# A change to a kernel

A Trainium2 kernel in raw Bass. Each change is traced through the code before it is run; then its result is given, and at the end why.

## The inputs

From the reference program:

~~~python
kernel_name = 'mk_metaformer_d1_conv_nchw512_r4_1ee51f'
~~~

The reference program's inputs, by name, type and shape:

~~~text
x: float32 [16, 128, 16, 16]
L0_conv_w_pw1: float32 [256, 128]
L0_conv_w_pw2: float32 [128, 256]
L0_conv_star_scale: float32 [1]
L0_conv_star_bias: float32 [1]
L0_conv_rw_fc1_w: float32 [64, 128, 1, 1]
L0_conv_rw_fc1_b: float32 [64]
L0_conv_rw_conv_w: float32 [64, 64, 1, 1]
L0_conv_rw_conv_b: float32 [64]
L0_conv_rw_fc2_w: float32 [1024, 64, 1, 1]
L0_conv_rw_fc2_b: float32 [1024]
L0_conv_sp_fc1_w: float32 [64, 128, 3, 3]
L0_conv_sp_fc1_b: float32 [64]
L0_conv_sp_fc2_w: float32 [1024, 64, 3, 3]
L0_conv_sp_fc2_b: float32 [1024]
L0_conv_complex_weights: float32 [16, 9, 4, 2]
L0_conv_spatial_weights: float32 [16, 16, 4]
L0_ffn_gate_w: float32 [8, 128]
L0_ffn_w1: float32 [8, 384, 128]
L0_ffn_w3: float32 [8, 384, 128]
L0_ffn_w2: float32 [8, 128, 384]
~~~

## The kernel

This version passes the check below. Parts that the changes do not touch are left out, as marked.

~~~python
from contextlib import ExitStack
import numpy as np
import concourse.bass as bass
from concourse import mybir
ALU = mybir.AluOpType
ACT = mybir.ActivationFunctionType
AX = mybir.AxisListType
F32 = mybir.dt.float32
F32R = mybir.dt.float32r
I32 = mybir.dt.int32
U32 = mybir.dt.uint32
F16 = mybir.dt.float16
ds = bass.ds
P = 128
DIM = 128
MED = 2 * DIM
NF = 4
SIZE = 16
FS = SIZE // 2 + 1
PIX = SIZE * SIZE
BATCH = 16
PAIRS = BATCH // 2
HALF = 64
TAPS = 9
PAD = SIZE + 2
NTOK = BATCH * PIX
TILES = NTOK // P
E = 8
HID = 384
HC = HID // P
SLOT_TILES = 2 * TILES + E
RUN_TILES = (2 * NTOK + E * (P - 1)) // P
BUFS = 8
AHEAD = 5
X_CHUNKS = (0, 1, 3, 5, PAIRS)
GROUPS = 4
GCOLS = 2 * TILES // GROUPS
EARLY = 4 * (PAIRS - 3)
LN_C_EPS = 1e-6
LN_T_EPS = 1e-5
def fourier_tables():
# ... lines 42 to 46 left out
    def at(ky, kx):
        return (ky % SIZE) * FS + kx
# ... lines 49 to 78 left out
    return (forward.transpose(1, 0, 2).astype(np.float32), inverse.transpose(1, 0, 2).astype(np.float32),
            np.ascontiguousarray(sel.astype(np.float32)))
def wait_done(eng, sem, count):
    if isinstance(count, int) and count <= 0:
        return
    eng.wait_ge(sem, count)
def wait_apart(eng, sem, count):
    if not isinstance(count, int):
        count = eng.to_reg(count)
        eng.wait_ge(sem, 1)
    wait_done(eng, sem, count)
def pair_loop(eng, step):
    step(0, 0)
    step(1, 1)
    with eng.Fori(1, PAIRS // 2 - 1) as n:
        for u in range(2):
            step(n * 2 + u, u)
    step(PAIRS - 2, 0)
    step(PAIRS - 1, 1)
def filter_loop(eng, step):
    for i in range(3):
        step(i, i % 2)
    with eng.Fori(1, PAIRS // 2 - 1) as n:
        for k in range(2):
            step(n * 2 + 1 + k, 1 - k)
    step(PAIRS - 1, 1)
def tile_loop(eng, step):
    for b in range(BUFS):
        step(b, b)
    with eng.Fori(1, SLOT_TILES // BUFS - 1) as n:
        for b in range(BUFS):
            step(n * BUFS + b, b)
    for b in range(RUN_TILES - (SLOT_TILES - BUFS)):
        step(SLOT_TILES - BUFS + b, b)
def first(i):
    return isinstance(i, int) and i == 0
def last(i, n):
    return isinstance(i, int) and i == n - 1
def deferred(i):
    return isinstance(i, int) and i >= PAIRS - 2
def flat(ap):
    return ap.rearrange("p a n -> p (a n)")
def metaformer(nc, io):
    with ExitStack() as ctx:
        def sb(name, shape, dt=F32):
            return ctx.enter_context(nc.sbuf_tensor(name, shape, dt))
        tn_dram = nc.dram_tensor("tn_dram", (NTOK, DIM), F32).ap()
        r_dram = nc.dram_tensor("r_dram", (2, 2, NF, PAIRS * 4 * P), F32).ap()
        y_dram = nc.dram_tensor("y_dram", (2 * NTOK + SLOT_TILES * P, DIM), F32).ap()
        ident = sb("ident", [P, P])
# ... lines 129 to 150 left out
        T = sb("T", [P, TILES, DIM])
# ... lines 152 to 155 left out
        tile_experts = sb("tile_experts", [1, SLOT_TILES // BUFS], I32)
# ... lines 157 to 160 left out
        xn = sb("xn", [P, 2, 4, DIM])
        xp = sb("xp", [P, 2, 2, PAD, PAD])
        xc = sb("xc", [P, 2, 512])
        s_all = sb("s_all", [P, PAIRS, SIZE, SIZE])
# ... lines 165 to 175 left out
        RS = sb("RS", [P, 2, 2, PAIRS, P], F32R)
# ... lines 177 to 182 left out
        with nc.sbuf_tensor("shared", [P, 7680], F32) as shared:
            pass
        sb("shared_low", [P, 7680 - E * HID])
        w3_hi = sb("w3_hi", [P, E * HID], F32R)
        rw2 = sb("rw2", [P, NF * MED])
        with nc.sbuf_tensor("star", [P, 2, PAIRS, 512], F32) as star, nc.sbuf_tensor("buf", [P, 8, 512], F32) as buf:
            pass
        w_lo = sb("w_lo", [P, 8192], F32R)
        nident = sb("nident", [P, P], F32R)
        xgt_hl = sb("xgt_hl", [P, 2, 2, P], F32R)
        relu_x, sq_x = buf[:, 0:2, :], buf[:, 2:4, :]
        fold = [[buf[:, 4 + 2 * u + e, :] for e in range(2)] for u in range(2)]
        vt_c = [[buf[:, 2 * u + m, :] for m in range(2)] for u in range(2)]
        tnt = [buf[:, 4, :], buf[:, 5, :]]
        sp2 = shared[:, 0:5 * NF * MED].rearrange("p (t n) -> p t n", t=5)
        sel, sel_b = spec[:, 0, PAIRS - 2:PAIRS, :], spec[0:SIZE * FS - P, 1, PAIRS - 2:PAIRS, :]
        def area(tensor, first_col):
            at = [first_col]
            def take(n):
                a = tensor[:, at[0]:at[0] + n]
                at[0] += n
                assert at[0] <= tensor.shape[1]
                return a
            return take
# ... lines 207 to 215 left out
        w2s = q(HC * E * DIM).rearrange("p (c n) -> p c n", c=HC)
# ... lines 217 to 234 left out
        hb = area(shared[:, :].bitcast(F16), 0)
        oh_s = [hb(P * GCOLS).rearrange("p (s n) -> p s n", n=GCOLS) for _ in range(2)]
        oh_j, oh_id = ([hb(SLOT_TILES * GCOLS).rearrange("p (j n) -> p j n", n=GCOLS) for _ in range(2)]
                       for _ in range(2))
        ff = area(shared[:, :], 0)
        xg, yo = ([ff(P) for _ in range(BUFS)] for _ in range(2))
        xgt = [[xgt_hl[:, u, h] for h in range(2)] for u in range(2)]
        silu, hid, hidt = ([ff(HID), ff(HID)] for _ in range(3))
        w1_hl = (RS[:].rearrange("p c g b m -> p (c g b m)")[:, 0:E * HID], w_lo[:, 0:E * HID])
        w3_hl = (w3_hi[:, :], w_lo[:, E * HID:2 * E * HID])
        w_chunks = [(n, c) for n in range(2) for c in range(E * HID // 512)]
        cc = area(star_area, 0)
        ya, yb = ([cc(512) for _ in range(PAIRS)] for _ in range(2))
        bank = [ctx.enter_context(nc.psum_tensor(f"bank{n}", [P, 512], F32)) for n in range(8)]
        ps_tr, ps_r, ps_pw, ps_x, ps_conv = bank[0], bank[1], bank[2:4], bank[4:6], bank[6:8]
        ps_w, ps_v, ps_y = bank[0:3], (bank[3:5], bank[5:7]), bank[7]
        ps_tot, ps_rank, ps_idx = bank[0], bank[1], bank[2]
        ps_lo = bank[3:7]
        p_x, p_y, p_h1, p_h3, p_ht = bank[0], bank[1], bank[2:4], bank[4:6], bank[6:8]
        S = {n: ctx.enter_context(nc.semaphore(n)) for n in (
            "ident_in consts_in tab_in x_in0 x_in1 x_in2 x_in3 route_in w1_in w3_in w2_in w_hi w_lo pad_zero coef_zero mhalf_set coef_ps "
            "coef_hi coef_lo coef_in a_stats a_aggr a_eps a_rstd a_norm a_tr a_xc a_xp a_pw a_conv a_rw1 a_relu_s "
            "a_relu_r a_rw2 a_rsum a_rows a_relu a_sq a_star a_fold a_dft a_spec r_cols r_full r_taps r_mm "
            "r_log r_max r_sub r_exp r_sum r_rec r_norm r_tr r_hi r_lo r_out0 r_out1 r_rows b_w b_sw b_p b_cross b_u b_y "
            "b_vt b_vts b_w2 b_t b_stats b_aggr b_eps b_rstd b_norm b_tn0 b_tn1 b_tr b_tnt "
# ... lines 260 to 262 left out
        S.update({f"{n}{b}": ctx.enter_context(nc.semaphore(f"{n}{b}")) for n in ("g_x", "y_out") for b in range(BUFS)})
        S.update({f"c_in{i}": ctx.enter_context(nc.semaphore(f"c_in{i}")) for i in range(PAIRS)})
        def star_at(j, i):
            return flat(star[:, j, ds(i, 1), :])
        def spec_at(lo, hi, e, i):
            return flat(spec[lo:hi, e, ds(i, 1), :])
        def tokens(i):
            return T[:, ds(i * 4, 4), :]
        CONSTS = 16 * 8
# ... lines 272 to 313 left out
            def store_tn(i, u):
                sp.wait_ge(S["b_norm"], i + 1)
                sp.dma_start(tn_dram[ds(i * (4 * P), 4 * P), :].rearrange("(p q) d -> p q d", p=P),
                             xn[:, u, :, :]).then_inc(S[f"b_tn{u}"], 16)
# ... lines 318 to 337 left out
        def _(pool):
# ... lines 339 to 344 left out
            def inv_std(aggr, added, done, eps, i, u):
                wait_apart(pool, S[aggr], i + 1)
                pool.tensor_scalar(var_eps[:, u, :], mv[:, u, :, 1], eps, None, ALU.add).then_inc(S[added], 1)
                wait_apart(pool, S[added], i + 1)
                pool.tensor_tensor(rstd[:, u, :], var_eps[:, u, :], mhalf[:, :], ALU.pow).then_inc(S[done], 1)
            def fold_rows(i, u):
                pool.wait_ge(S["a_star"], i * 2 + 2)
                wait_done(pool, S["a_dft"], i * 2 - 2)
                pool.tensor_tensor(fold[u][0], star_at(0, i), star_at(1, i), ALU.add).then_inc(S["a_fold"], 1)
                pool.tensor_tensor(fold[u][1], star_at(0, i), star_at(1, i), ALU.subtract)\
                    .then_inc(S["a_fold"], 1)
            def phase_a(i, u):
                if not deferred(i):
                    fold_rows(i, u)
                    inv_std("a_aggr", "a_eps", "a_rstd", LN_C_EPS, i + 2, u)
                if last(i, PAIRS):
                    fold_rows(PAIRS - 2, 0)
# ... lines 362 to 397 left out
            def spatial(i, u):
                for j in range(2):
                    pool.wait_ge(S["b_sw"], i * 2 + j + 1)
                    wait_done(pool, S["b_vt"], i * 2 - 2)
                    pool.tensor_tensor(u_c[u][j], star_at(j, i), sw_c[j], ALU.mult).then_inc(S["b_u"], 1)
            def spectral(i, u):
                for e in range(2):
                    pool.wait_ge(S["b_cross"], i * 2 + e + 1)
                    wait_done(pool, S["b_vt"], i * 2 - 2)
                    pool.tensor_tensor(y_c[u][e], prod[e], cross[e], ALU.add).then_inc(S["b_y"], 1)
            def phase_b(i, u):
                if not last(i, PAIRS):
                    spatial(i + 1, 1 - u)
                if not first(i):
                    inv_std("b_aggr", "b_eps", "b_rstd", LN_T_EPS, i - 1, 1 - u)
                if not last(i, PAIRS):
                    spectral(i + 1, 1 - u)
# ... lines 415 to 420 left out
            def gather(j):
                wait_done(pool, S["f_tr"], j - BUFS + 1)
                pool.indirect_dma_start(xg[j % BUFS], None, tn_dram, bass.IndirectOffsetOnAxis(
                    ap=idx_gather[:, j:j + 1], axis=0)).then_inc(S[f"g_x{j % BUFS}"], 16)
            def scatter(j):
                pool.wait_ge(S["f_ys"], j + 1)
                pool.indirect_dma_start(y_dram, bass.IndirectOffsetOnAxis(ap=idx_scatter[:, j:j + 1], axis=0),
                                        yo[j % BUFS], None).then_inc(S[f"y_out{j % BUFS}"], 16)
            pool.wait_ge(S["g_idx"], 1)
            for j in range(AHEAD):
                gather(j)
            for j in range(RUN_TILES):
                if j + AHEAD < RUN_TILES:
                    gather(j + AHEAD)
                if j == 2:
                    pool.wait_ge(S["s_idx"], 1)
                if j >= 2:
                    scatter(j - 2)
            for j in range(RUN_TILES - 2, RUN_TILES):
                scatter(j)
            for i in range(PAIRS):
                pool.wait_ge(S["c_weighed"], i + 1)
                tiles = T[:, 4 * i:4 * i + 4, :].rearrange("p t d -> p (t d)")
                pool.tensor_tensor(tiles, tiles, ya[i], ALU.add).then_inc(S["c_sum"], 1)
        @block.scalar
        def _(act):
            act.dma_start(ident[:, :], io["ident"]).then_inc(S["ident_in"], 16)
            act.dma_start(rw1[:, :], io["rw1"]).then_inc(S["consts_in"], 16)
            act.dma_start(star_sb[:, :], io["star_sb"].partition_broadcast(P)).then_inc(S["consts_in"], 16)
# ... lines 450 to 456 left out
            def image(i, u):
                act.wait_ge(S["a_tr"], i + 1)
                wait_done(act, S["a_rw1"], i - 1)
                act.activation(xc[:, u, :], ps_tr[:, :], ACT.Copy).then_inc(S["a_xc"], 1)
                wait_done(act, S["a_conv"], i - 1)
                act.activation(xp[:, u, :, 1:SIZE + 1, 1:SIZE + 1],
                               ps_tr[:, :].rearrange("p (g a b) -> p g a b", g=2, a=SIZE), ACT.Copy)\
                    .then_inc(S["a_xp"], 1)
            def star_relu(i):
                for j in range(2):
                    act.wait_ge(S["a_pw"], i * 2 + j + 1)
                    wait_done(act, S["a_sq"], i * 2 + j - 1)
                    act.activation(relu_x[:, j, :], ps_pw[j][:, :], ACT.Relu).then_inc(S["a_relu"], 1)
            def star_square(i):
                for j in range(2):
                    act.wait_ge(S["a_relu"], i * 2 + j + 1)
                    wait_done(act, S["a_star"], i * 2 + j - 1)
                    act.activation(sq_x[:, j, :], relu_x[:, j, :], ACT.Square).then_inc(S["a_sq"], 1)
            def phase_a(i, u):
# ... lines 476 to 489 left out
                act.activation(r2[:, :], ps_r[:, 0:PIX], ACT.Relu, bias=route1_b[:, 2:3],
                               accum_out=rsum[:, ds(i, 1)]).then_inc(S["a_rsum"], 1)
            act.wait_ge(S["pad_zero"], 1)
            image(0, 0)
# ... lines 494 to 496 left out
            act.activation(coef_hl[:, 0, 0:4 * P], ps_x[0][0:NF, :], ACT.Copy).then_inc(S["coef_hi"], 1)
            act.activation(coef_hl[:, 0, 4 * P:4 * P + PIX], sw_rows[:, :], ACT.Copy).then_inc(S["coef_hi"], 1)
            act.wait_ge(S["r_sub"], 1)
            lg_flat = lg[:].rearrange("p s f c b -> p (s f c b)")
# ... lines 501 to 506 left out
            def spatial(i):
                for j in range(2):
                    act.wait_ge(S["b_w"], i * 6 + j + 1)
                    wait_done(act, S["b_u"], i * 2 + j - 1)
                    act.activation(sw_c[j], ps_w[j][:, :], ACT.Copy).then_inc(S["b_sw"], 1)
            def branch_copy(i, u, m):
                act.wait_ge(S["b_vt"], i * 2 + m + 1)
                wait_done(act, S["b_w2"], i - 1)
                act.activation(vt_c[u][m], ps_v[u][m][:, :], ACT.Copy).then_inc(S["b_vts"], 1)
            def gate_copy(i, u):
                act.wait_ge(S["b_tr"], i + 1)
                wait_done(act, S["b_gate"], i - 1)
                act.activation(tnt[u], ps_v[1 - u][0][:, :], ACT.Copy).then_inc(S["b_tnt"], 1)
            def phase_b(i, u):
                if not last(i, PAIRS):
                    spatial(i + 1)
                branch_copy(i, u, 0)
                if not isinstance(i, int) or 2 <= i < PAIRS - 1:
                    gate_copy(i - 2, u)
                branch_copy(i, u, 1)
            spatial(0)
            filter_loop(act, phase_b)
            def weight_high(n):
                act.wait_ge(S[("w1_in", "w3_in")[n]], 16)
                act.wait_ge(S["b_w"], 6 * PAIRS)
                if n == 1:
                    act.wait_ge(S["b_vt"], 2 * PAIRS)
                act.activation((w1_hl, w3_hl)[n][0], (w1s, w3s)[n], ACT.Copy).then_inc(S["w_hi"], 1)
            def weight_low(k):
                n, c = w_chunks[k]
                act.wait_ge(S["w_dif"], k + 1)
                act.activation((w1_hl, w3_hl)[n][1][:, c * 512:(c + 1) * 512], ps_lo[k % 4][:, :], ACT.Copy)\
                    .then_inc(S["w_lo"], 1)
            act.activation(nident[:, :], ident[:, :], ACT.Copy, scale=-1.0).then_inc(S["w_neg"], 1)
            weight_high(0)
            gate_copy(PAIRS - 3, 1)
# ... lines 543 to 545 left out
            for k in range(4):
                weight_low(k)
            act.wait_ge(S["q_ready"], 1)
            act.activation(q_exp, q_diff, ACT.Exp).then_inc(S["q_exp_done"], 1)
            for k in range(4, len(w_chunks)):
                weight_low(k)
            def x_high(j, u):
                act.wait_ge(S["f_tr"], j + 1)
                wait_done(act, S["f_h"], j - 1)
                act.activation(xgt[u][0], p_x[:, 0:P], ACT.Copy).then_inc(S["f_xh"], 1)
            def hidden_copy(j, u):
                act.wait_ge(S["f_ht"], j + 1)
                wait_done(act, S["f_y"], j - 1)
                act.activation(hidt[u], p_ht[u][:, 0:HID], ACT.Copy).then_inc(S["f_hts"], 1)
            def step(j, u):
                if not last(j, RUN_TILES):
                    x_high(j + 1, 1 - u)
                act.wait_ge(S["f_h"], j + 1)
                wait_done(act, S["f_act"], j - 1)
                act.activation(silu[u], p_h1[u][:, 0:HID], ACT.Silu).then_inc(S["f_silu"], 1)
                if not first(j):
                    hidden_copy(j - 1, 1 - u)
            x_high(0, 0)
            tile_loop(act, lambda j, b: step(j, b % 2))
            hidden_copy(RUN_TILES - 1, (RUN_TILES - 1) % 2)
            def weigh(i):
                act.wait_ge(S[f"c_in{i}"], 32)
                for t in range(4):
                    cols = slice(t * DIM, (t + 1) * DIM)
                    op = act.activation(ya[i][:, cols], ya[i][:, cols], ACT.Copy,
                                        scale=mix[:, 0, 4 * i + t:4 * i + t + 1])
                op.then_inc(S["c_weighed"], 1)
# ... lines 578 to 587 left out
        def _(pe):
            pe.wait_ge(S["ident_in"], 16)
            def transposes(i, u):
                pe.wait_ge(S["a_norm"], i + 1)
                wait_done(pe, S["a_xp"], i)
                for t in range(4):
                    mm = pe.transpose(ps_tr[:, t * P:(t + 1) * P], xn[:, u, t, :], ident[:, :])
                mm.then_inc(S["a_tr"], 1)
            def star_matmul(i, u):
                pe.wait_ge(S["a_xc"], i + 1)
                for j in range(2):
                    wait_done(pe, S["a_relu"], i * 2 + j - 1)
                    for g in range(2):
                        mm = pe.matmul(ps_pw[j][:, g * MED:(g + 1) * MED],
                                       xc[:, u, (2 * g + j) * P:(2 * g + j + 1) * P], wp1[:, :], start=True, stop=True)
                    mm.then_inc(S["a_pw"], 1)
            def forward(i, u):
                for e in range(2):
                    pe.wait_ge(S["a_fold"], i * 2 + e + 1)
                    wait_done(pe, S["a_spec"], i * 2 + e - 1)
                    pe.matmul(ps_x[e][:, :], fwd[:, e, :], fold[u][e], start=True, stop=True).then_inc(S["a_dft"], 1)
            def phase_a(i, u):
# ... lines 610 to 615 left out
                for t in range(TAPS):
                    for g in range(2):
                        mm = pe.matmul(ps_conv[u][HALF * g:HALF * g + HALF, 0:PIX], sp1[:, t, :],
                                       xp[:, u, g, t // 3:t // 3 + SIZE, t % 3:t % 3 + SIZE],
                                       start=(t == 0), stop=(t == TAPS - 1))
                mm.then_inc(S["a_conv"], 1)
                wait_done(pe, S["a_rsum"], i)
                for g in range(2):
# ... lines 624 to 668 left out
            def filters(i, order):
                free = ((("b_cross", i * 2 - 1),), (("b_p", i * 2),), (("b_cross", i * 2),),
                        (("b_sw", i * 2 + 1),), (("b_sw", i * 2 + 2),), (("b_p", i * 2 + 1),))
                for n in order:
                    for name, count in free[n]:
                        wait_done(pe, S[name], count)
                    pe.matmul(ps_w[n % 3][:, :], coef[:, ring[n], :],
                              RS[:, :, :, ds(i, 1), :].rearrange("r c g b m -> r g c (b m)"), start=True, stop=True)\
                        .then_inc(S["b_w"], 1)
# ... lines 678 to 697 left out
            def project(i, u):
                pe.wait_ge(S["b_vts"], i * 2 + 2)
                wait_done(pe, S["b_t"], i)
                for t in range(4):
                    for m in range(2):
                        mm = pe.matmul(ps_y[:, t * P:(t + 1) * P], vt_c[u][m][:, t * P:(t + 1) * P], wp2[:, m, :],
                                       start=(m == 0), stop=(m == 1))
                mm.then_inc(S["b_w2"], 1)
            def turn_tokens(i, u):
                pe.wait_ge(S["b_norm"], i + 1)
                wait_done(pe, S["b_vts"], min(2 * PAIRS, i * 2 + 4) if isinstance(i, int) else i * 2 + 4)
                for t in range(4):
                    mm = pe.transpose(ps_v[1 - u][0][:, t * P:(t + 1) * P], xn[:, u, t, :], ident[:, :])
                mm.then_inc(S["b_tr"], 1)
            def gating(i, u):
                pe.wait_ge(S["b_tnt"], i + 1)
                for t in range(4):
                    mm = pe.matmul(ps_v[1 - u][1][:, t * P:(t + 1) * P], tnt[u][:, t * P:(t + 1) * P], gate[:, :],
                                   start=True, stop=True)
                mm.then_inc(S["b_gate"], 1)
            def phase_b(i, u):
                lagging = not isinstance(i, int) or 2 <= i < PAIRS - 1
# ... lines 720 to 741 left out
            def weight_rest(k):
                n, c = w_chunks[k]
                cols = slice(c * 512, (c + 1) * 512)
                pe.wait_ge(S["w_hi"], n + 1)
                wait_done(pe, S["w_lo"], k - 3)
                pe.matmul(ps_lo[k % 4][:, :], ident[:, :], (w1s, w3s)[n][:, cols], start=True, stop=False)
                pe.matmul(ps_lo[k % 4][:, :], nident[:, :], (w1_hl, w3_hl)[n][0][:, cols], start=False, stop=True)\
                    .then_inc(S["w_dif"], 1)
# ... lines 750 to 760 left out
            for g in range(GROUPS):
                pe.wait_ge(S["q_oh_ready"], g + 1)
                for n in range(GCOLS):
                    mm = pe.matmul(ps_idx[:, g * SLOT_TILES:(g + 1) * SLOT_TILES], oh_s[g % 2][:, :, n],
                                   oh_id[g % 2][:, :, n], start=(n == 0), stop=(n == GCOLS - 1))
                mm.then_inc(S["q_oh_used"], 1)
            def transpose_x(j, b):
                pe.wait_ge(S[f"g_x{b}"], (j - b) * (16 // BUFS) + 16)
                wait_done(pe, S["f_xt"], j)
                pe.transpose(p_x[:, 0:P], xg[b], ident[:, :]).then_inc(S["f_tr"], 1)
            def turn(j, u):
                pe.wait_ge(S["f_act"], j + 1)
                wait_done(pe, S["f_hts"], j - 1)
                for c in range(HC):
                    mm = pe.transpose(p_ht[u][:, c * P:(c + 1) * P], hid[u][:, c * P:(c + 1) * P], ident[:, :])
                mm.then_inc(S["f_ht"], 1)
            def down(j, u, e):
                pe.wait_ge(S["f_hts"], j + 1)
                wait_done(pe, S["f_ys"], j)
                for c in range(HC):
                    mm = pe.matmul(p_y[:, 0:DIM], hidt[u][:, c * P:(c + 1) * P], w2s[:, c, ds(e * DIM, DIM)],
                                   start=(c == 0), stop=(c == HC - 1))
                mm.then_inc(S["f_y"], 1)
            def step(j, b):
                u = b % 2
                if not last(j, RUN_TILES):
                    transpose_x(j + 1, (b + 1) % BUFS)
                if b == 0:
                    word = pe.snap(word_reg, min_val=0, max_val=E ** (BUFS + 2) - 1)
                    held[:] = [(word // E ** k) % E for k in range(BUFS + 2)]
                cols = ds(held[b] * HID, HID)
                pe.wait_ge(S["f_xt"], j + 1)
                wait_done(pe, S["f_act"], j - 1)
                for n, (xs, ws) in enumerate(((0, 0), (0, 1), (1, 0))):
                    for psum, w_hl in ((p_h1[u], w1_hl), (p_h3[u], w3_hl)):
                        mm = pe.matmul(psum[:, 0:HID], xgt[u][xs], w_hl[ws][:, cols], start=(n == 0), stop=(n == 2))
                mm.then_inc(S["f_h"], 1)
                if b == 2 and (not isinstance(j, int) or j + BUFS < RUN_TILES):
                    pe.reg_load(word_reg, tile_experts[0:1, ds((j - b) // BUFS + 1, 1)])
                if not first(j):
                    turn(j - 1, 1 - u)
                if not isinstance(j, int) or j >= 2:
                    down(j - 2, u, held[b - 2])
            held = []
            word_reg = pe.alloc_register("tile_experts_word")
            transpose_x(0, 0)
            pe.wait_ge(S["w_hi"], 2)
            pe.wait_ge(S["w_lo"], len(w_chunks))
            pe.wait_ge(S["w2_in"], 16)
            pe.wait_ge(S["q_tables"], 1)
            pe.reg_load(word_reg, tile_experts[0:1, 0:1])
            tile_loop(pe, step)
            turn(RUN_TILES - 1, (RUN_TILES - 1) % 2)
            for j in range(RUN_TILES - 2, RUN_TILES):
                down(j, j % 2, held[j % BUFS])
        @block.vector
        def _(dve):
            def stats(ph, i, u):
                for t in range(4):
                    op = dve.bn_stats(st6[:, u, t, :], flat(T[:, ds(i * 4 + t, 1), :]))
                op.then_inc(S[ph + "_stats"], 1)
                wait_apart(dve, S[ph + "_stats"], i + 1)
                for t in range(4):
                    op = dve.bn_aggr(mv[:, u, t, :], st6[:, u, t, :])
                op.then_inc(S[ph + "_aggr"], 1)
            def normalise(ph, i, u):
                dve.wait_ge(S[ph + "_rstd"], i + 1)
                for t in range(4):
                    op = dve.tensor_scalar(xn[:, u, t, :], flat(T[:, ds(i * 4 + t, 1), :]), mv[:, u, t, 0:1],
                                           rstd[:, u, t:t + 1], ALU.subtract, ALU.mult)
                op.then_inc(S[ph + "_norm"], 1)
            def star_scale(i):
                for j in range(2):
                    dve.wait_ge(S["a_sq"], i * 2 + j + 1)
                    dve.tensor_scalar(star_at(j, i), sq_x[:, j, :], star_s, star_b, ALU.mult, ALU.add)\
                        .then_inc(S["a_star"], 1)
            def spectrum_copy(i):
                for e in range(2):
                    dve.wait_ge(S["a_dft"], i * 2 + e + 1)
                    dve.tensor_copy(spec_at(0, P, e, i), ps_x[e][:, :]).then_inc(S["a_spec"], 1)
# ... lines 841 to 866 left out
            dve.wait_ge(S["a_rows"], PAIRS)
            dve.tensor_tensor(rows[:, 0], rows[:, 1], s_all[:, :, :, SIZE - 1], ALU.subtract).then_inc(S["r_cols"], 1)
            dve.tensor_tensor(rows[:, 2], rows[:, 1], s_all[:, :, :, 0], ALU.subtract).then_inc(S["r_cols"], 1)
            dve.wait_ge(S["r_cols"], 2)
# ... lines 871 to 919 left out
            def filter_products(i, e):
                n_p, n_s = (2, 3) if e == 0 else (4, 5)
                dve.wait_ge(S["b_w"], i * 6 + n_p + 1)
                wait_done(dve, S["b_y"], i * 2 + e - 1)
                dve.tensor_tensor(prod[e], spec_at(0, P, e, i), ps_w[n_p % 3][:, :], ALU.mult)\
                    .then_inc(S["b_p"], 1)
                dve.wait_ge(S["b_w"], i * 6 + n_s + 1)
                dve.tensor_tensor(cross[e][0:64], spec_at(64, P, e, i), ps_w[n_s % 3][0:64, :], ALU.mult)
                dve.tensor_tensor(cross[e][64:P], spec_at(0, 64, e, i), ps_w[n_s % 3][64:P, :], ALU.mult)\
                    .then_inc(S["b_cross"], 1)
            def residual(i, u):
                dve.wait_ge(S["b_w2"], i + 1)
                dve.tensor_tensor(tokens(i), tokens(i), ps_y[:, :].rearrange("p (t d) -> p t d", t=4), ALU.add)\
                    .then_inc(S["b_t"], 1)
                wait_apart(dve, S["b_t"], i + 1)
                stats("b", i, u)
            def normalise_tokens(i, u):
                wait_done(dve, S[f"b_tn{u}"], i * 8 - 8 * u)
                wait_done(dve, S["b_tr"], i - 1)
                normalise("b", i, u)
            def logit_copy(i, u):
                dve.wait_ge(S["b_gate"], i + 1)
                dve.tensor_copy(logits[:, ds(i * 4, 4), :],
                                ps_v[1 - u][1][:, :].rearrange("p (t e) -> p t e", t=4)[:, :, 0:E])\
                    .then_inc(S["b_logit"], 1)
            done = [0]
            def then(op):
                done[0] += 1
                op.then_inc(S["q_dve"], 1)
                dve.wait_ge(S["q_dve"], done[0])
            def by_tile(a):
                return a.rearrange("p (t e) -> p t e", e=E)
            def over_experts(a, n):
                return a.unsqueeze(2).to_broadcast([P, n, E])
            def top_two(t0, t1):
                n = t1 - t0
                def part(a):
                    return by_tile(a)[:, t0:t1]
# ... lines 958 to 994 left out
            top_two(EARLY, TILES)
            dve.tensor_tensor(q_diff, q_m[1], q_m[0], ALU.subtract).then_inc(S["q_ready"], 1)
            dve.tensor_tensor(q_cnt.bitcast(F16)[:, 0:TILES * E], q_oh[0], q_oh[1], ALU.add).then_inc(S["q_ready"], 1)
            dve.wait_ge(S["q_count"], 2)
# ... lines 999 to 1022 left out
            for g in range(GROUPS):
                u, cols = g % 2, slice(g * GCOLS, (g + 1) * GCOLS)
                wait_done(dve, S["q_oh_used"], g - 1)
                dve.tensor_tensor(oh_j[u], tile_row, q_high[:, cols].unsqueeze(1).to_broadcast(
                    [P, SLOT_TILES, GCOLS]), ALU.is_equal).then_inc(S["q_oh_tile"], 1)
                dve.tensor_tensor(oh_s[u], slot_row, q_low[:, cols].unsqueeze(1).to_broadcast(
                    [P, P, GCOLS]), ALU.is_equal)
                dve.wait_ge(S["q_oh_tile"], g + 1)
                dve.tensor_tensor(oh_id[u], oh_j[u], id_row.unsqueeze(1).to_broadcast(
                    [P, SLOT_TILES, GCOLS]), ALU.mult).then_inc(S["q_oh_ready"], 1)
            dve.wait_ge(S["q_exp_done"], 1)
            then(dve.tensor_scalar(q_den, q_exp, 1.0, None, ALU.add))
# ... lines 1035 to 1037 left out
            by_group = ps_idx[:, 0:GROUPS * SLOT_TILES]
            then(dve.scalar_tensor_tensor(out=q_ids, in0=by_group, scalar=0.0, in1=q_offset, op0=ALU.is_gt, op1=ALU.mult))
            then(dve.tensor_tensor(q_ids, q_ids, by_group, ALU.add))
            then(dve.tensor_reduce(q_v, q_ids.rearrange("p (g j) -> p j g", g=GROUPS), AX.X, ALU.add))
            then(dve.tensor_scalar(idx_tokens[:, :], q_v, -1.0, 0.0, ALU.add, ALU.max))
            dve.tensor_scalar(idx_gather[:, :], idx_tokens[:, :], NTOK - 1, None, ALU.bitwise_and).then_inc(S["g_idx"], 1)
            def x_low(j, u):
                dve.wait_ge(S["f_xh"], j + 1)
                wait_done(dve, S["f_h"], j - 1)
                dve.tensor_tensor(xgt[u][1], p_x[:, 0:P], xgt[u][0].bitcast(F32), ALU.subtract).then_inc(S["f_xt"], 1)
            def y_copy(j, b):
                dve.wait_ge(S["f_y"], j + 1)
                wait_done(dve, S[f"y_out{b}"], (j - b) * (16 // BUFS))
                dve.tensor_copy(yo[b], p_y[:, 0:DIM]).then_inc(S["f_ys"], 1)
            def step(j, b):
                u = b % 2
                if not last(j, RUN_TILES):
                    x_low(j + 1, 1 - u)
                if not isinstance(j, int) or j >= 3:
                    y_copy(j - 3, (b - 3) % BUFS)
                dve.wait_ge(S["f_silu"], j + 1)
                wait_done(dve, S["f_ht"], j - 1)
                dve.tensor_tensor(hid[u], silu[u], p_h3[u][:, 0:HID], ALU.mult).then_inc(S["f_act"], 1)
            then(dve.tensor_tensor(q_jcmp.rearrange("p (e j) -> p e j", e=E), q_jtok.rearrange("p (e j) -> p e j", e=E),
                                   q_pend.unsqueeze(2).to_broadcast([P, E, SLOT_TILES]), ALU.is_ge))
            then(dve.tensor_reduce(q_inv, q_jcmp.rearrange("p (e j) -> p j e", e=E), AX.X, ALU.add))
            then(dve.scalar_tensor_tensor(out=q_digit[0:1, :], in0=q_inv[0:1, :], scalar=float(E - 1),
                                          in1=q_power[0:1, :], op0=ALU.min, op1=ALU.mult))
            then(dve.tensor_reduce(q_wordf[0:1, :], q_digit[0:1, :].rearrange("p (n b) -> p n b", b=BUFS),
# ... lines 1067 to 1072 left out
            dve.tensor_tensor(tile_experts[0:1, 1:words], tile_experts[0:1, 1:words], q_word[0:1, 1:words],
                              ALU.bitwise_or).then_inc(S["q_tables"], 1)
            then(dve.tensor_scalar(q_inv, q_v, 0.0, None, ALU.is_equal))
            then(dve.tensor_tensor(q_inv, q_inv, q_trash, ALU.mult))
            then(dve.tensor_tensor(q_v, q_v, q_inv, ALU.add))
            dve.tensor_scalar(idx_scatter[:, :], q_v, -1.0, None, ALU.add).then_inc(S["s_idx"], 1)
            x_low(0, 0)
            tile_loop(dve, step)
            for j in range(RUN_TILES - 3, RUN_TILES):
                y_copy(j, j % BUFS)
            for i in range(PAIRS):
                dve.wait_ge(S[f"c_in{i}"], 32)
                dve.wait_ge(S["c_sum"], i + 1)
                for t in range(4):
                    tile = T[:, 4 * i + t, :]
                    op = dve.scalar_tensor_tensor(out=tile, in0=yb[i][:, t * DIM:(t + 1) * DIM],
# ... lines 1089 to 1091 left out
def layouts(x, L0_conv_w_pw1, L0_conv_w_pw2, L0_conv_star_scale, L0_conv_star_bias, L0_conv_rw_fc1_w,
# ... lines 1093 to 1099 left out
    return {
# ... lines 1101 to 1107 left out
        "route1_b": c(np.tile(np.stack([L0_conv_sp_fc1_b, L0_conv_rw_fc1_b, L0_conv_rw_conv_b], axis=1), (2, 1))),
# ... lines 1109 to 1122 left out
def kernel(**inputs):
    import concourse.bacc as bacc
    from concourse.bass_utils import run_bass_kernel_spmd
    arrays = layouts(**{k: np.asarray(a) for k, a in inputs.items()})
    nc = bacc.Bacc("TRN2", target_bir_lowering=False, num_devices=1)
    io = {k: nc.dram_tensor(f"in_{k}", a.shape, mybir.dt.from_np(a.dtype), kind="ExternalInput").ap()
          for k, a in arrays.items()}
    io["out"] = nc.dram_tensor("out", (NTOK, DIM), F32, kind="ExternalOutput").ap()
    metaformer(nc, io)
    r = run_bass_kernel_spmd(nc, [{f"in_{k}": a for k, a in arrays.items()}], core_ids=[0])
    out = r.results[0]["out"].reshape(PAIRS, P, 4, DIM).transpose(0, 2, 1, 3)
    return np.ascontiguousarray(out.reshape(BATCH, SIZE, SIZE, DIM).transpose(0, 3, 1, 2))
~~~

## The check

Each version is built for the chip and then run in the instruction-level simulator with its race detector on. The run must end, and the outputs must be finite and agree with the reference within bounds. A version can fail by a data race, a semaphore race, a deadlock, NaN or inf, wrong values, a read of memory that it has not written, or a refusal by the build. The simulator fills memory that was never written with NaN and refuses most reads of bytes that still belong to an earlier tile.

## Change 1, to the kernel above

~~~diff
--- before.py
+++ after.py
@@ -31,7 +31,9 @@
 SLOT_TILES = 2 * TILES + E
 RUN_TILES = (2 * NTOK + E * (P - 1)) // P
 BUFS = 8
-AHEAD = 5
+AHEAD = 7
+DEEP = 4
+X_LEAD, TURN_LAG, DOWN_LAG = 2, 2, 4
 X_CHUNKS = (0, 1, 3, 5, PAIRS)
 GROUPS = 4
 GCOLS = 2 * TILES // GROUPS
@@ -102,14 +104,6 @@
         for k in range(2):
             step(n * 2 + 1 + k, 1 - k)
     step(PAIRS - 1, 1)
-def tile_loop(eng, step):
-    for b in range(BUFS):
-        step(b, b)
-    with eng.Fori(1, SLOT_TILES // BUFS - 1) as n:
-        for b in range(BUFS):
-            step(n * BUFS + b, b)
-    for b in range(RUN_TILES - (SLOT_TILES - BUFS)):
-        step(SLOT_TILES - BUFS + b, b)
 def first(i):
     return isinstance(i, int) and i == 0
 def last(i, n):
@@ -189,7 +183,7 @@
             pass
         w_lo = sb("w_lo", [P, 8192], F32R)
         nident = sb("nident", [P, P], F32R)
-        xgt_hl = sb("xgt_hl", [P, 2, 2, P], F32R)
+        xgt_hl = sb("xgt_hl", [P, DEEP, 2, P], F32R)
         relu_x, sq_x = buf[:, 0:2, :], buf[:, 2:4, :]
         fold = [[buf[:, 4 + 2 * u + e, :] for e in range(2)] for u in range(2)]
         vt_c = [[buf[:, 2 * u + m, :] for m in range(2)] for u in range(2)]
@@ -238,19 +232,26 @@
                        for _ in range(2))
         ff = area(shared[:, :], 0)
         xg, yo = ([ff(P) for _ in range(BUFS)] for _ in range(2))
-        xgt = [[xgt_hl[:, u, h] for h in range(2)] for u in range(2)]
-        silu, hid, hidt = ([ff(HID), ff(HID)] for _ in range(3))
+        xgt = [[xgt_hl[:, u, h] for h in range(2)] for u in range(DEEP)]
+        xn_left = area(xn[:].rearrange("p u t d -> p (u t d)"), 0)
+        half_left = area(s_all[:].rearrange("p b h w -> p (b h w)"), 0)
+        silu = [ff(HID), ff(HID), half_left(HID), half_left(HID)]
+        hid = [ff(HID), ff(HID), xn_left(HID), xn_left(HID)]
+        hidt = [ff(HID), ff(HID), half_left(HID), half_left(HID)]
         w1_hl = (RS[:].rearrange("p c g b m -> p (c g b m)")[:, 0:E * HID], w_lo[:, 0:E * HID])
         w3_hl = (w3_hi[:, :], w_lo[:, E * HID:2 * E * HID])
         w_chunks = [(n, c) for n in range(2) for c in range(E * HID // 512)]
         cc = area(star_area, 0)
         ya, yb = ([cc(512) for _ in range(PAIRS)] for _ in range(2))
-        bank = [ctx.enter_context(nc.psum_tensor(f"bank{n}", [P, 512], F32)) for n in range(8)]
+        psum = ctx.enter_context(nc.psum_tensor("psum", [P, 8, 512], F32))
+        bank = [psum[:, n, :] for n in range(8)]
         ps_tr, ps_r, ps_pw, ps_x, ps_conv = bank[0], bank[1], bank[2:4], bank[4:6], bank[6:8]
         ps_w, ps_v, ps_y = bank[0:3], (bank[3:5], bank[5:7]), bank[7]
         ps_tot, ps_rank, ps_idx = bank[0], bank[1], bank[2]
         ps_lo = bank[3:7]
-        p_x, p_y, p_h1, p_h3, p_ht = bank[0], bank[1], bank[2:4], bank[4:6], bank[6:8]
+        p_x, p_y = ([bank[n][:, s * P:(s + 1) * P] for s in range(DEEP)] for n in range(2))
+        p_h1, p_h3 = ([bank[n + u][:, 0:HID] for u in range(3)] for n in (2, 5))
+        p_ht = [psum[:, n:n + 3, HID:512] for n in (2, 5)]
         S = {n: ctx.enter_context(nc.semaphore(n)) for n in (
             "ident_in consts_in tab_in x_in0 x_in1 x_in2 x_in3 route_in w1_in w3_in w2_in w_hi w_lo pad_zero coef_zero mhalf_set coef_ps "
             "coef_hi coef_lo coef_in a_stats a_aggr a_eps a_rstd a_norm a_tr a_xc a_xp a_pw a_conv a_rw1 a_relu_s "
@@ -429,15 +430,13 @@
             pool.wait_ge(S["g_idx"], 1)
             for j in range(AHEAD):
                 gather(j)
-            for j in range(RUN_TILES):
+            for j in range(RUN_TILES + DOWN_LAG):
                 if j + AHEAD < RUN_TILES:
                     gather(j + AHEAD)
-                if j == 2:
+                if j == DOWN_LAG:
                     pool.wait_ge(S["s_idx"], 1)
-                if j >= 2:
-                    scatter(j - 2)
-            for j in range(RUN_TILES - 2, RUN_TILES):
-                scatter(j)
+                if j >= DOWN_LAG:
+                    scatter(j - DOWN_LAG)
             for i in range(PAIRS):
                 pool.wait_ge(S["c_weighed"], i + 1)
                 tiles = T[:, 4 * i:4 * i + 4, :].rearrange("p t d -> p (t d)")
@@ -549,25 +548,28 @@
             act.activation(q_exp, q_diff, ACT.Exp).then_inc(S["q_exp_done"], 1)
             for k in range(4, len(w_chunks)):
                 weight_low(k)
-            def x_high(j, u):
+            def x_high(j):
                 act.wait_ge(S["f_tr"], j + 1)
-                wait_done(act, S["f_h"], j - 1)
-                act.activation(xgt[u][0], p_x[:, 0:P], ACT.Copy).then_inc(S["f_xh"], 1)
-            def hidden_copy(j, u):
+                wait_done(act, S["f_h"], j - DEEP + 1)
+                act.activation(xgt[j % DEEP][0], p_x[j % DEEP], ACT.Copy).then_inc(S["f_xh"], 1)
+            def gated(j):
+                act.wait_ge(S["f_h"], j + 1)
+                wait_done(act, S["f_act"], j - DEEP + 1)
+                act.activation(silu[j % DEEP], p_h1[j % 3], ACT.Silu).then_inc(S["f_silu"], 1)
+            def hidden_copy(j):
                 act.wait_ge(S["f_ht"], j + 1)
-                wait_done(act, S["f_y"], j - 1)
-                act.activation(hidt[u], p_ht[u][:, 0:HID], ACT.Copy).then_inc(S["f_hts"], 1)
-            def step(j, u):
-                if not last(j, RUN_TILES):
-                    x_high(j + 1, 1 - u)
-                act.wait_ge(S["f_h"], j + 1)
-                wait_done(act, S["f_act"], j - 1)
-                act.activation(silu[u], p_h1[u][:, 0:HID], ACT.Silu).then_inc(S["f_silu"], 1)
-                if not first(j):
-                    hidden_copy(j - 1, 1 - u)
-            x_high(0, 0)
-            tile_loop(act, lambda j, b: step(j, b % 2))
-            hidden_copy(RUN_TILES - 1, (RUN_TILES - 1) % 2)
+                wait_done(act, S["f_y"], j - DEEP + 1)
+                act.activation(hidt[j % DEEP].rearrange("p (c n) -> p c n", c=HC), p_ht[j % 2], ACT.Copy)\
+                    .then_inc(S["f_hts"], 1)
+            for j in range(X_LEAD):
+                x_high(j)
+            for j in range(RUN_TILES + TURN_LAG):
+                if j + X_LEAD < RUN_TILES:
+                    x_high(j + X_LEAD)
+                if j < RUN_TILES:
+                    gated(j)
+                if j >= TURN_LAG:
+                    hidden_copy(j - TURN_LAG)
             def weigh(i):
                 act.wait_ge(S[f"c_in{i}"], 32)
                 for t in range(4):
@@ -764,55 +766,55 @@
                     mm = pe.matmul(ps_idx[:, g * SLOT_TILES:(g + 1) * SLOT_TILES], oh_s[g % 2][:, :, n],
                                    oh_id[g % 2][:, :, n], start=(n == 0), stop=(n == GCOLS - 1))
                 mm.then_inc(S["q_oh_used"], 1)
-            def transpose_x(j, b):
-                pe.wait_ge(S[f"g_x{b}"], (j - b) * (16 // BUFS) + 16)
-                wait_done(pe, S["f_xt"], j)
-                pe.transpose(p_x[:, 0:P], xg[b], ident[:, :]).then_inc(S["f_tr"], 1)
-            def turn(j, u):
+            def transpose_x(j):
+                pe.wait_ge(S[f"g_x{j % BUFS}"], 16 * (j // BUFS + 1))
+                wait_done(pe, S["f_xt"], j - DEEP + 1)
+                pe.transpose(p_x[j % DEEP], xg[j % BUFS], ident[:, :]).then_inc(S["f_tr"], 1)
+            def turn(j):
                 pe.wait_ge(S["f_act"], j + 1)
                 wait_done(pe, S["f_hts"], j - 1)
                 for c in range(HC):
-                    mm = pe.transpose(p_ht[u][:, c * P:(c + 1) * P], hid[u][:, c * P:(c + 1) * P], ident[:, :])
+                    mm = pe.transpose(p_ht[j % 2][:, c, :], hid[j % DEEP][:, c * P:(c + 1) * P], ident[:, :])
                 mm.then_inc(S["f_ht"], 1)
-            def down(j, u, e):
+            def down(j):
                 pe.wait_ge(S["f_hts"], j + 1)
-                wait_done(pe, S["f_ys"], j)
+                wait_done(pe, S["f_ys"], j - DEEP + 1)
                 for c in range(HC):
-                    mm = pe.matmul(p_y[:, 0:DIM], hidt[u][:, c * P:(c + 1) * P], w2s[:, c, ds(e * DIM, DIM)],
+                    mm = pe.matmul(p_y[j % DEEP], hidt[j % DEEP][:, c * P:(c + 1) * P],
+                                   w2s[:, c, ds(expert.pop(j) * DIM if c == HC - 1 else expert[j] * DIM, DIM)],
                                    start=(c == 0), stop=(c == HC - 1))
                 mm.then_inc(S["f_y"], 1)
-            def step(j, b):
-                u = b % 2
-                if not last(j, RUN_TILES):
-                    transpose_x(j + 1, (b + 1) % BUFS)
-                if b == 0:
+            def hidden(j):
+                if j % BUFS == 0:
                     word = pe.snap(word_reg, min_val=0, max_val=E ** (BUFS + 2) - 1)
-                    held[:] = [(word // E ** k) % E for k in range(BUFS + 2)]
-                cols = ds(held[b] * HID, HID)
+                    expert.update({j + k: (word // E ** k) % E for k in range(BUFS)})
+                cols = ds(expert[j] * HID, HID)
                 pe.wait_ge(S["f_xt"], j + 1)
-                wait_done(pe, S["f_act"], j - 1)
+                wait_done(pe, S["f_act"], j - 2)
                 for n, (xs, ws) in enumerate(((0, 0), (0, 1), (1, 0))):
-                    for psum, w_hl in ((p_h1[u], w1_hl), (p_h3[u], w3_hl)):
-                        mm = pe.matmul(psum[:, 0:HID], xgt[u][xs], w_hl[ws][:, cols], start=(n == 0), stop=(n == 2))
+                    for h, w_hl in ((p_h1[j % 3], w1_hl), (p_h3[j % 3], w3_hl)):
+                        mm = pe.matmul(h, xgt[j % DEEP][xs], w_hl[ws][:, cols], start=(n == 0), stop=(n == 2))
                 mm.then_inc(S["f_h"], 1)
-                if b == 2 and (not isinstance(j, int) or j + BUFS < RUN_TILES):
-                    pe.reg_load(word_reg, tile_experts[0:1, ds((j - b) // BUFS + 1, 1)])
-                if not first(j):
-                    turn(j - 1, 1 - u)
-                if not isinstance(j, int) or j >= 2:
-                    down(j - 2, u, held[b - 2])
-            held = []
+                if j % BUFS == 2 and j + BUFS < RUN_TILES:
+                    pe.reg_load(word_reg, tile_experts[0:1, j // BUFS + 1:j // BUFS + 2])
+            expert = {}
             word_reg = pe.alloc_register("tile_experts_word")
-            transpose_x(0, 0)
+            for j in range(X_LEAD):
+                transpose_x(j)
             pe.wait_ge(S["w_hi"], 2)
             pe.wait_ge(S["w_lo"], len(w_chunks))
             pe.wait_ge(S["w2_in"], 16)
             pe.wait_ge(S["q_tables"], 1)
             pe.reg_load(word_reg, tile_experts[0:1, 0:1])
-            tile_loop(pe, step)
-            turn(RUN_TILES - 1, (RUN_TILES - 1) % 2)
-            for j in range(RUN_TILES - 2, RUN_TILES):
-                down(j, j % 2, held[j % BUFS])
+            for j in range(RUN_TILES + DOWN_LAG):
+                if j + X_LEAD < RUN_TILES:
+                    transpose_x(j + X_LEAD)
+                if j < RUN_TILES:
+                    hidden(j)
+                if TURN_LAG <= j < RUN_TILES + TURN_LAG:
+                    turn(j - TURN_LAG)
+                if j >= DOWN_LAG:
+                    down(j - DOWN_LAG)
         @block.vector
         def _(dve):
             def stats(ph, i, u):
@@ -1041,23 +1043,19 @@
             then(dve.tensor_reduce(q_v, q_ids.rearrange("p (g j) -> p j g", g=GROUPS), AX.X, ALU.add))
             then(dve.tensor_scalar(idx_tokens[:, :], q_v, -1.0, 0.0, ALU.add, ALU.max))
             dve.tensor_scalar(idx_gather[:, :], idx_tokens[:, :], NTOK - 1, None, ALU.bitwise_and).then_inc(S["g_idx"], 1)
-            def x_low(j, u):
+            def x_low(j):
                 dve.wait_ge(S["f_xh"], j + 1)
-                wait_done(dve, S["f_h"], j - 1)
-                dve.tensor_tensor(xgt[u][1], p_x[:, 0:P], xgt[u][0].bitcast(F32), ALU.subtract).then_inc(S["f_xt"], 1)
-            def y_copy(j, b):
+                wait_done(dve, S["f_h"], j - DEEP + 1)
+                dve.tensor_tensor(xgt[j % DEEP][1], p_x[j % DEEP], xgt[j % DEEP][0].bitcast(F32), ALU.subtract)\
+                    .then_inc(S["f_xt"], 1)
+            def gate_product(j):
+                dve.wait_ge(S["f_silu"], j + 1)
+                wait_done(dve, S["f_ht"], j - DEEP + 1)
+                dve.tensor_tensor(hid[j % DEEP], silu[j % DEEP], p_h3[j % 3], ALU.mult).then_inc(S["f_act"], 1)
+            def y_copy(j):
                 dve.wait_ge(S["f_y"], j + 1)
-                wait_done(dve, S[f"y_out{b}"], (j - b) * (16 // BUFS))
-                dve.tensor_copy(yo[b], p_y[:, 0:DIM]).then_inc(S["f_ys"], 1)
-            def step(j, b):
-                u = b % 2
-                if not last(j, RUN_TILES):
-                    x_low(j + 1, 1 - u)
-                if not isinstance(j, int) or j >= 3:
-                    y_copy(j - 3, (b - 3) % BUFS)
-                dve.wait_ge(S["f_silu"], j + 1)
-                wait_done(dve, S["f_ht"], j - 1)
-                dve.tensor_tensor(hid[u], silu[u], p_h3[u][:, 0:HID], ALU.mult).then_inc(S["f_act"], 1)
+                wait_done(dve, S[f"y_out{j % BUFS}"], 16 * (j // BUFS))
+                dve.tensor_copy(yo[j % BUFS], p_y[j % DEEP]).then_inc(S["f_ys"], 1)
             then(dve.tensor_tensor(q_jcmp.rearrange("p (e j) -> p e j", e=E), q_jtok.rearrange("p (e j) -> p e j", e=E),
                                    q_pend.unsqueeze(2).to_broadcast([P, E, SLOT_TILES]), ALU.is_ge))
             then(dve.tensor_reduce(q_inv, q_jcmp.rearrange("p (e j) -> p j e", e=E), AX.X, ALU.add))
@@ -1076,10 +1074,15 @@
             then(dve.tensor_tensor(q_inv, q_inv, q_trash, ALU.mult))
             then(dve.tensor_tensor(q_v, q_v, q_inv, ALU.add))
             dve.tensor_scalar(idx_scatter[:, :], q_v, -1.0, None, ALU.add).then_inc(S["s_idx"], 1)
-            x_low(0, 0)
-            tile_loop(dve, step)
-            for j in range(RUN_TILES - 3, RUN_TILES):
-                y_copy(j, j % BUFS)
+            for j in range(X_LEAD):
+                x_low(j)
+            for j in range(RUN_TILES + DOWN_LAG):
+                if j + X_LEAD < RUN_TILES:
+                    x_low(j + X_LEAD)
+                if j < RUN_TILES:
+                    gate_product(j)
+                if j >= DOWN_LAG:
+                    y_copy(j - DOWN_LAG)
             for i in range(PAIRS):
                 dve.wait_ge(S[f"c_in{i}"], 32)
                 dve.wait_ge(S["c_sum"], i + 1)
~~~

### Trace

1. The hunks in order.
- Constants: `AHEAD` 5 to 7, `DEEP = 4`, leads and lags 2, 2, 4.
- `tile_loop` is removed; the expert loops become unrolled Python loops.
- `xgt_hl` grows to 4 slots.
- `silu`, `hid`, `hidt` get 4 slots; slots 2 and 3 lie in `s_all` (`silu`, `hidt`) and in `xn` (`hid`).
- PSUM becomes one tensor `psum` [P, 8, 512]. `p_x` is four 128-column slices of bank 0, `p_y` four of bank 1, `p_h1` banks 2 to 4 and `p_h3` banks 5 to 7 (columns 0:384), `p_ht[0]` columns 384:512 of banks 2 to 4, `p_ht[1]` the same of banks 5 to 7.
- Pool: scatter lag 4.
- ACT: `x_high`, `gated`, `hidden_copy` with new counts on `f_h`, `f_act`, `f_y`.
- PE: `transpose_x`, `hidden`, `turn`, `down`, the dict `expert`, waits on `f_xt`, `f_act`, `f_hts`, `f_ys`.
- DVE: `x_low`, `gate_product`, `y_copy` and their loop.

2. Constants and space. NTOK = 4096, TILES = 32, SLOT_TILES = 72, RUN_TILES = (8192 + 1016) // 128 = 71. `shared` still gives 16 × 128 + 6 × 384 = 4352 columns, below 7680 − 3072 = 4608. `xn` holds 1024 columns and gives 768; `s_all` holds 2048 and gives 1536, so the `area` asserts hold. `xgt_hl` grows by 4 × 128 × 4 = 2048 bytes per partition; the SBUF total cannot be formed, since many allocations are left out. PSUM is 8 × 512 × 4 = 16 KiB per partition, all eight banks.

3. Do the build-time indices hold? `expert.update` at j = 0, 8, ..., 64 fills keys 0 to 71. `down(j)` pops key j on c = 2, four trips after `hidden(j)` read it, so no key is missing. The `reg_load` fires for j = 2, ..., 58 and loads words 1 to 8 of the 9 in `tile_experts`; j = 66 fails `66 + 8 < 71`. In `hidden_copy` both sides are [P, 3, 128], and each `p_ht[j % 2][:, c, :]` written by `turn` lies inside one bank. The lines that pack the tile word are partly left out; the new code reads digits 0 to 7 only, while the old one also read digits 8 and 9 through `held[b - 2]` at b = 0, 1. Register pressure from the values held in `expert` is a builder matter on which the Trainium skill does not say.

4. Bank 0, first trip. PE issues `transpose_x(0)` and `transpose_x(1)` in the prologue.
- `transpose_x(0)`: waits `g_x0 >= 16`; `wait_done(pe, S["f_xt"], -3)` emits nothing; writes columns 0:128; `f_tr` becomes 1.
- ACT `x_high(0)`: waits `f_tr >= 1`, reads bank 0 columns 0:128 on 128 partitions.
- `transpose_x(1)`: waits `g_x1 >= 16`; the `f_xt` count is 1 − 4 + 1 = −2, so nothing is emitted; writes bank 0 columns 128:256.
What orders that write against the read of `x_high(0)`? PE waits on no ACT or DVE semaphore between the two transposes, and ACT waits only for the first transpose. The old line `wait_done(pe, S["f_xt"], j)` held transpose j until both readers of tile j − 1 had finished with the bank, and it is gone. The Trainium skill, page "PSUM — Partial Sum Buffer", states that two engines on one bank and quadrant at once collide even at disjoint columns, and that the guard belongs on the bank, not on the address. This is an unordered TensorE write and ScalarE read of bank 0.

5. Bank 0, further pairs and later trips. DVE `x_low(0)` waits `f_xh >= 1` and reads columns 0:128. ACT `x_high(1)` waits only `f_tr >= 2` and reads columns 128:256. Nothing orders the two, and that page counts a ScalarE read against a VectorE read as a collision too. Middle trip: `transpose_x(35)` waits `f_xt >= 32`, which covers tiles up to 31 and protects the bytes of slot 3. The reads for tile 34 wait only on `f_tr >= 35` and `f_xh >= 35`; on PE, `hidden(32)` asked only `f_xt >= 33`. So transpose 35 is unordered with the reads of tile 34. Last trip: transpose 70 waits `f_xt >= 67` and stands in the same relation to tile 69. The conflict recurs on every tile.

6. Banks 2 to 7. `turn(j)` writes all three banks of its group at columns 384:512. At PE trip 2: `hidden(2)` writes banks 4 and 7 and raises `f_h` to 3; `turn(0)` follows, waits `f_act >= 1`, and writes banks 2, 3, 4. ACT `gated(2)` reads bank 4 after `f_h >= 3`, and `gated(1)` reads bank 3 after `f_h >= 2`. `f_act >= 1` covers tile 0 only, so both reads are unordered with the transposes. Likewise `hidden_copy(0)` reads banks 2 to 4 while `hidden(3)`, which waits `f_act >= 1` alone, writes bank 2. On exact bytes the counts are right: `f_act >= j − 2` frees the slot of tile j − 3, and `f_hts >= j − 1` frees `p_ht` of tile j − 2. On banks they are not enough.

7. Bank 1. `down(1)` waits `f_hts >= 2` and no `f_ys` (count −2), and writes columns 128:256 while `y_copy(0)` reads columns 0:128 after `f_y >= 1`. This is another unordered pair. The accumulation itself is sound: each group of three matmuls closes before the next `start=True` in that bank, and `turn` is issued after the six matmuls of `hidden`.

8. SBUF slots. `xgt` slot j % 4 is rewritten after `f_h >= j − 3`, which is `hidden(j − 4)`. `silu` waits `f_act >= j − 3`, `hid` waits `f_ht >= j − 3`, `hidt` waits `f_y >= j − 3`; each frees tile j − 4. `yo[0]` for j = 8 waits `y_out0 >= 16`. `gather(8)` waits `f_tr >= 1`, the reader of `xg[0]`. Each slot is written before its first read under the new name. The write of `hid[2]` into `xn` must follow the `store_tn` DMAs; `gate_product(2)` follows the gathers through `f_tr`, `f_h` and `f_silu`, but the Pool wait on `b_tn0`/`b_tn1` is in lines left out, as are the lines that place tables in `s_all`, so this point stays open.

9. Deadlock? Pool trip j issues `gather(j + 7)`, which needs `f_tr >= j`, then `scatter(j − 4)`, which needs `y_copy(j − 4)` from DVE trip j. That needs PE trip j, whose `transpose_x(j + 2)` needs a gather issued five Pool trips earlier. `down(j − 4)` needs `hidden_copy(j − 4)` from ACT trip j − 2. `y_copy(j − 4)` needs `scatter(j − 12)`, issued at Pool trip j − 8. Every wait points to an earlier trip or earlier in the same trip, and the loops to 74 and 72 cover tiles 0 to 70. No cycle forms.

10. Weighing. The byte-level waits and the counts are consistent, so neither a hang nor a semaphore race is expected. The missing order on PSUM banks is in the printed lines and holds on every schedule: first `transpose_x(1)` against `x_high(0)` in bank 0, then `x_low(0)` against `x_high(1)`, then banks 2 to 7 and bank 1. A refusal by the build for SBUF space or registers is possible and would come earlier, but no printed line shows it. The version should fail by a PSUM bank conflict in bank 0 at the start of the expert loop.

Verdict before the run: it fails with a data race (chance of passing: 12 in 100).

### Result

The version failed with a data race.

~~~text
PsumBankConflict: PSUM bank conflict (core 0): PE WRITE(psum) and the earlier Activation READ(psum) both use PSUM bank 0, partitions 0-31, and nothing orders them: the earlier instruction is Activation instruction #140 and engine PE is only synchronized with Activation instructions through #135.
Prior Instruction I-1392 : ACT Activation wait:S[f_tr]>=1 out=[dt.float32r@xgt_hl_set:[[1024, 128], [1, 128]]] in=[dt.float32@psum_set:[[4096, 128], [1, 128]], 0, 1, 0] func=ActivationFunctionType.Copy  update:S[f_xh]++1
Current Instruction I-2952 :  PE Matmult wait:S[g_x1]>=16 out=[dt.float32@psum_set+128:[[4096, 128], [1, 128]]] in=[dt.float32@ident_set:[[128, 128], [1, 128]], dt.float32@shared_set+128:[[7680, 128], [1, 128]]] start_tensor_calc=True stop_tensor_calc=True is_transpose=True tile_size=(128, 128) tile_position=(0, 0)  update:S[f_tr]++1
~~~

## Trying a fix

Step 4 found it: PE's transpose waiting on `g_x1` writes `psum_set+128` in bank 0, while ACT's `f_tr` >= 1 copy reads column 0; PE is synchronized through #135, not #140. Steps 6 and 7 name the same slip in banks 2 to 7 and 1, mended here too.

~~~diff
--- before.py
+++ after.py
@@ -251,6 +251,6 @@
         ps_lo = bank[3:7]
         p_x, p_y = ([bank[n][:, s * P:(s + 1) * P] for s in range(DEEP)] for n in range(2))
-        p_h1, p_h3 = ([bank[n + u][:, 0:HID] for u in range(3)] for n in (2, 5))
-        p_ht = [psum[:, n:n + 3, HID:512] for n in (2, 5)]
+        p_h1, p_h3 = ([bank[n + u][:, 0:HID] for u in range(2)] for n in (2, 4))
+        p_ht = [bank[n][:, 0:HID].rearrange("p (c n) -> p c n", c=HC) for n in (6, 7)]
         S = {n: ctx.enter_context(nc.semaphore(n)) for n in (
             "ident_in consts_in tab_in x_in0 x_in1 x_in2 x_in3 route_in w1_in w3_in w2_in w_hi w_lo pad_zero coef_zero mhalf_set coef_ps "
@@ -556,5 +556,5 @@
                 act.wait_ge(S["f_h"], j + 1)
                 wait_done(act, S["f_act"], j - DEEP + 1)
-                act.activation(silu[j % DEEP], p_h1[j % 3], ACT.Silu).then_inc(S["f_silu"], 1)
+                act.activation(silu[j % DEEP], p_h1[j % 2], ACT.Silu).then_inc(S["f_silu"], 1)
             def hidden_copy(j):
                 act.wait_ge(S["f_ht"], j + 1)
@@ -769,5 +769,5 @@
             def transpose_x(j):
                 pe.wait_ge(S[f"g_x{j % BUFS}"], 16 * (j // BUFS + 1))
-                wait_done(pe, S["f_xt"], j - DEEP + 1)
+                wait_done(pe, S["f_xt"], j)
                 pe.transpose(p_x[j % DEEP], xg[j % BUFS], ident[:, :]).then_inc(S["f_tr"], 1)
             def turn(j):
@@ -779,5 +779,5 @@
             def down(j):
                 pe.wait_ge(S["f_hts"], j + 1)
-                wait_done(pe, S["f_ys"], j - DEEP + 1)
+                wait_done(pe, S["f_ys"], j)
                 for c in range(HC):
                     mm = pe.matmul(p_y[j % DEEP], hidt[j % DEEP][:, c * P:(c + 1) * P],
@@ -791,7 +791,7 @@
                 cols = ds(expert[j] * HID, HID)
                 pe.wait_ge(S["f_xt"], j + 1)
-                wait_done(pe, S["f_act"], j - 2)
+                wait_done(pe, S["f_act"], j - 1)
                 for n, (xs, ws) in enumerate(((0, 0), (0, 1), (1, 0))):
-                    for h, w_hl in ((p_h1[j % 3], w1_hl), (p_h3[j % 3], w3_hl)):
+                    for h, w_hl in ((p_h1[j % 2], w1_hl), (p_h3[j % 2], w3_hl)):
                         mm = pe.matmul(h, xgt[j % DEEP][xs], w_hl[ws][:, cols], start=(n == 0), stop=(n == 2))
                 mm.then_inc(S["f_h"], 1)
@@ -1052,5 +1052,5 @@
                 dve.wait_ge(S["f_silu"], j + 1)
                 wait_done(dve, S["f_ht"], j - DEEP + 1)
-                dve.tensor_tensor(hid[j % DEEP], silu[j % DEEP], p_h3[j % 3], ALU.mult).then_inc(S["f_act"], 1)
+                dve.tensor_tensor(hid[j % DEEP], silu[j % DEEP], p_h3[j % 2], ALU.mult).then_inc(S["f_act"], 1)
             def y_copy(j):
                 dve.wait_ge(S["f_y"], j + 1)
~~~

Each write into banks 0 and 1 now follows the last read of the previous tile; banks 2 to 7 hold one tile each, freed by `f_act` >= j - 1 or `f_hts` >= j - 1. The stricter counts point to earlier trips, since `x_low(j + 1)` comes in trip j - 1, so no deadlock is expected. Four-slot SBUF rings, leads and lags stay. The reuse of `xn` and `s_all`, whose last readers are partly left out, is the main remaining risk. Chance of passing: 82 in 100.

The patched version passed the check.

The pass confirms that the bank waits and the separate `p_ht` banks suffice in the simulator; the patched version was not run on a chip. No hunk was tested alone. The patch cures the fault. It gives up `p_h1` and `p_h3` three deep and the overlap between the column slots of `p_x` and `p_y`, but keeps the four-slot SBUF buffers, leads and lags. The copy reads columns 0:128, not just "column 0".

## Why change 1 failed

The Trainium skill, page "PSUM — Partial Sum Buffer", decides the case: two engines must not touch one bank and quadrant at once, even at disjoint columns. Before the change, `wait_done(pe, S["f_xt"], j)` protected bank 0, `wait_done(pe, S["f_ys"], j)` protected bank 1, and `p_ht` had banks of its own.

A chip would be harmed when the two accesses overlap: the same page gives a collision error and mostly wrong data for the reader.

The trace in hindsight. Step 4 decided it, and its pair is the one in the message. Two lists of waits are short: in step 5 the reads for tile 34 also wait `f_h >= 31`, and in step 6 `hidden(3)` also waits `f_xt >= 4`. Neither wait orders the pair in question. Steps 2, 3 and 8 left points open on left-out lines or the builder: SBUF total, registers, tile word, reuse of `xn` and `s_all`. The build accepted the kernel, and the patched version leaves these points as they were, so its pass settles them for the check only. The further conflicts of steps 5 to 7 were not reported by the failing run, which stopped at bank 0; the patched version passed with none of them reported. In it a bank may still hold several column slots, but `transpose_x` and `down` wait for the previous tile's readers, and `hidden` and `turn` for those of the tile two before, which used the same banks.

To carry over. When a change deepens a pipeline by cutting one PSUM bank into column slots, check each wait against the bank and quadrant, not the columns: accesses of two different engines among PE, ScalarE and VectorE that share a bank and a quadrant must be ordered, whichever slots they use, and so must a ScalarE read and a VectorE read. A count such as `j - DEEP + 1` frees the slot's bytes only, and emits no wait on the first trips.
